# A change to a kernel

A Trainium2 kernel in Tile. Each change is traced through the code before it is run; then its result is given, and at the end why.

## The inputs

From the reference program:

~~~python
kernel_name = 'mk_macaron_d2_jaxref_r4_e44e8f'
~~~

The reference program's inputs, by name, type and shape:

~~~text
L0_attn_x: float32 [2, 2048, 256]
L0_attn_Wq: float32 [256, 256]
L0_attn_Wk: float32 [256, 256]
L0_attn_Wv: float32 [256, 256]
L0_attn_Wff: float32 [256, 256]
L0_attn_bff: float32 [256]
L0_ffn_gate_w: float32 [6, 256]
L0_ffn_gate_b: float32 [6]
L0_ffn_ew1: float32 [6, 256, 256]
L0_ffn_ew2: float32 [6, 256, 256]
L0_ffn_ew3: float32 [6, 256, 256]
L0_ffn_fc1: float32 [256, 256]
L0_ffn_fc2: float32 [256, 256]
L0_ffn_fc3: float32 [256, 256]
L1_attn_w_q: float32 [256, 256]
L1_attn_w_k: float32 [256, 256]
L1_attn_w_v: float32 [256, 256]
L1_attn_w_o: float32 [256, 256]
L1_attn_rel_emb: float32 [65, 16]
L1_ffn_wf: float32 [256, 256]
L1_ffn_uf: float32 [256, 256]
L1_ffn_bf: float32 [256]
L1_ffn_wi: float32 [256, 256]
L1_ffn_ui: float32 [256, 256]
L1_ffn_bi: float32 [256]
L1_ffn_wc: float32 [256, 256]
L1_ffn_uc: float32 [256, 256]
L1_ffn_bc: float32 [256]
L1_ffn_wo: float32 [256, 256]
L1_ffn_uo: float32 [256, 256]
L1_ffn_bo: float32 [256]
L1_ffn_in_c: float32 [256]
~~~

## The kernel

This version passes the check below. Parts that the changes do not touch are left out, as marked.

~~~python
from contextlib import ExitStack
import concourse.bass as bass
import concourse.tile as tile
from concourse import mybir
from concourse.bass import ds, ts
from concourse.bass_types import dram_disjoint_views
from concourse.masks import make_identity
from concourse._compat import with_exitstack
F32 = mybir.dt.float32
AF = mybir.ActivationFunctionType
ALU = mybir.AluOpType
AX = mybir.AxisListType
PSUM = bass.MemoryType.PSUM
DRAM = bass.MemoryType.DRAM
P = 128
B = 2
S = 2048
D = 256
H = 16
DH = 16
NT = B * S
NC = NT // P
TB = 512
NTB = NT // TB
CPB = TB // P
SB = S // TB
NKB = S // P
NE = 6
NF = NE + 1
G = 4
J = 4
# ... lines 32 to 34 left out
MASKED = -1e30
EPS = 1e-5
@with_exitstack
def macaron_kernel(ctx: ExitStack, tc: tile.TileContext, t: dict, out: bass.AP):
    nc = tc.nc
    const = ctx.enter_context(tc.tile_pool(name="const", bufs=1))
    ident = const.tile([P, P], F32, name="ident")
# ... lines 42 to 55 stand in the diff
    def bank():
        return psum.tile([P, TB], F32, name="s")
    def tokens_slot():
        return slots.tile([P, CPB, D], F32, name="b")
    def features_slot():
        return slots.tile([P, 2, TB], F32, name="b")
    def pool(stack, name, bufs=1, side=None):
        return stack.enter_context(
            tc.tile_pool(name=name, bufs=bufs, side=side, reuse_waits="tile")
        )
    class Norm:
        def __init__(self):
            self.mv, self.rstd, self.xn, self.xnT = {}, {}, {}, {}
        def stat(self, b, c):
            if c == 0:
                self.mv[b] = small.tile([P, CPB, 2], F32, name="mv", bufs=NTB)
# ... lines 72 to 74 left out
        def root(self, b):
            ve = small.tile([P, CPB], F32, name="ve")
            nc.gpsimd.tensor_scalar_add(ve, self.mv[b][:, :, 1], EPS)
            self.rstd[b] = small.tile([P, CPB], F32, name="rstd", bufs=NTB)
# ... lines 79 to 83 left out
        def normal(self, b, engine, dst=None):
            self.xn[b] = tokens_slot() if dst is None else dst
            mv, rstd = self.mv.pop(b), self.rstd.pop(b)
            for c in range(CPB):
                engine.tensor_scalar(
                    self.xn[b][:, c, :], x[:, b * CPB + c, :], mv[:, c, 0:1],
                    rstd[:, c : c + 1], ALU.subtract, ALU.mult,
                )
        def turn(self, b):
            self.xnT[b] = features_slot()
            for kc in range(2):
                pt = bank()
                for c in range(CPB):
                    nc.tensor.transpose(pt[:, ts(c, P)], self.xn[b][:, c, ts(kc, P)], ident)
                nc.scalar.copy(self.xnT[b][:, kc, :], pt)
    def load(pool, name, src=None):
        src = t[name] if src is None else src
        w = pool.tile(list(src.shape), F32, name=name)
        nc.sync.dma_start(out=w, in_=src)
# ... lines 103 to 108 stand in the diff
                ps, lhsT=w[:, kc, cols], rhs=rhs[:, kc, :],
                start=start and kc == 0, stop=stop and kc == 1,
            )
    ENGINES = {mybir.EngineType.PE, mybir.EngineType.Activation, mybir.EngineType.DVE}
    HB = NTB // 2
    HC = NC // 2
    NST = 2 * HC + NE - 1
    EW = 3 * D
    dram0 = ctx.enter_context(tc.tile_pool(name="dram0", bufs=1, space=DRAM))
# ... lines 118 to 120 left out
    def moe(w, ws, gate_w, gate_b, rev, tri, iota, z, behind, last, gathered):
        with ExitStack() as s:
            keep = pool(s, "moe_keep")
            sm = pool(s, "moe_sm")
            wk = pool(s, "moe_wk", 3)
            ones = keep.tile([P, P], F32, name="ones")
            nc.vector.memset(ones, 1.0)
            xn, xnT = z.xn, z.xnT
            weight, place, oneh, half, hh = {}, {}, {}, {}, {}
            def norm(b):
                normal(b)
                if b not in xnT:
# ... lines 133 to 136 left out
            def normal(b):
                if b not in xn:
                    z.normal(b, nc.vector, keep.tile([P, CPB, D], F32, name=f"xn{b}"))
            def some(shape, name, dtype=F32):
                return sm.tile(shape, dtype, name=name)
            def route(h):
                full = [P, HC, NE]
                pg = bank()
                for kc in range(2):
                    for j in range(HB):
                        nc.tensor.matmul(
                            pg[rows(j), :], lhsT=gate_w[:, kc, :], rhs=xnT[h * HB + j][:, kc, :],
                            start=kc == 0, stop=kc == 1,
                        )
                lgT = wk.tile([P, TB], F32, name="lgT", bufs=1)
                nc.scalar.copy(lgT, pg)
                pl = bank()
                for c in range(CPB):
                    nc.tensor.transpose(pl[:, ts(c, P)], lgT[:, ts(c, P)], ident)
                prob = some(full, "prob")
                nc.vector.tensor_tensor(
# ... lines 158 to 160 left out
                    ALU.add,
                )
                nc.vector.tensor_scalar_max(prob, prob, -87.0)
                nc.scalar.activation(prob, prob, AF.Exp, scale=-1.0)
                nc.vector.tensor_scalar_add(prob, prob, 1.0)
                nc.vector.reciprocal(prob, prob)
                col = [small.tile([P, HC, 1], F32, name=f"col{i}", bufs=2) for i in range(2)]
# ... lines 168 to 170 left out
                for i in range(2):
                    src = prob if i == 0 else rest
                    m, r = col[i], col[2]
                    nc.vector.tensor_reduce(m[:, :, 0], src, AX.X, ALU.max)
                    nc.vector.tensor_tensor(cand, src, m.to_broadcast(full), ALU.is_equal)
                    nc.vector.tensor_tensor(cand, cand, rev.to_broadcast(full), ALU.mult)
                    nc.vector.tensor_reduce(r[:, :, 0], cand, AX.X, ALU.max)
                    hot = oh[:, ts(i, HC), :]
                    nc.vector.tensor_tensor(hot, cand, r.to_broadcast(full), ALU.is_equal)
                    if i == 0:
                        nc.vector.scalar_tensor_tensor(rest, hot, -2.0, prob, ALU.mult, ALU.add)
                wsum = col[3]
                nc.vector.tensor_tensor(wsum, col[0], col[1], ALU.add)
                nc.vector.tensor_scalar_add(wsum, wsum, 1e-8)
                nc.vector.reciprocal(wsum, wsum)
                for i in range(2):
                    nc.vector.scalar_tensor_tensor(
                        col[i], col[i], 0.5, wsum, ALU.mult, ALU.mult
                    )
                weight[h], oneh[h] = col, oh
            def sort(h):
# ... lines 192 to 196 left out
                nc.tensor.matmul(pc[:, n : 2 * n], lhsT=ones, rhs=flat, start=True, stop=True)
# ... lines 198 to 202 left out
                while d < 2 * HC:
                    old, now = sums
                    nc.vector.tensor_copy(now[:, :d], old[:, :d])
                    nc.vector.tensor_tensor(now[:, d:], old[:, d:], old[:, :-d], ALU.add)
# ... lines 207 to 215 left out
                first = some([P, NE], "first")
# ... lines 217 to 229 left out
                at = place[h] = small.tile([P, 2 * HC], mybir.dt.int32, name="at", bufs=2)
# ... lines 231 to 280 left out
            def experts(h, exi, between):
# ... lines 282 to 317 left out
                def down(i):
# ... lines 319 to 326 left out
                    nc.scalar.copy(y, po[:, 0:D])
                    nc.sync.dma_start(out=results[h][ts(i, P), :], in_=y)
# ... lines 329 to 339 left out
            def combine(h, c):
                for i in range(2):
                    yg = (wk if gathered is None else gathered).tile(
                        [P, D], F32, name="yg", bufs=6 if gathered is None else 12
                    )
                    k = i * HC + c
                    nc.gpsimd.indirect_dma_start(
                        out=yg, out_offset=None, in_=results[h],
                        in_offset=bass.IndirectOffsetOnAxis(ap=place[h][:, k : k + 1], axis=0),
                    )
                    xs = x[:, h * HC + c, :]
                    nc.vector.scalar_tensor_tensor(
                        xs, yg, weight[h][i][:, c, :], xs, ALU.mult, ALU.add
# ... lines 353 to 358 left out
            with tc.manual_schedule(engines={mybir.EngineType.Pool}):
                stats(0)
                stats(1)
                norm(0)
                stats(2)
                norm(1)
# ... lines 365 to 367 left out
                norm(2)
                shared_part(0, 2)
                norm(3)
# ... lines 371 to 385 left out
                norm(4)
                norm(5)
# ... lines 388 to 393 left out
                norm(6)
                norm(7)
# ... lines 396 to 411 left out
                def rest(n):
                    for _ in range(n):
                        c = next(chunks, None)
                        if c is not None:
# ... lines 416 to 423 left out
                down(7)
                rest(4)
                if gathered is None:
                    rest(HC)
            xnT.clear()
            return rest
# ... lines 430 to 436 stand in the diff
            self.mnegs = []
            for n in range(2):
# ... lines 439 to 444 stand in the diff
            self.norm.stat(blk, c)
            if c == CPB - 1:
                self.norm.root(blk)
                self.norm.normal(blk, nc.gpsimd)
                self.add_bias(blk)
        def add_bias(self, blk):
            if self.bias is not None:
                xs = x[:, ts(blk, CPB), :]
                nc.gpsimd.tensor_tensor(xs, xs, self.bias.to_broadcast([P, CPB, D]), ALU.add)
        def ln_transpose(self, b, qc):
            self.norm.turn(b * SB + qc)
            del self.norm.xn[b * SB + qc]
        def xnT(self, b, qc):
            return self.norm.xnT[b * SB + qc]
        def values(self, v, wv, b, qc, half, row):
            w = HV * VW
            nc.gpsimd.memset(v[:, :, w:], 0.0)
            dst = v[:, :, 0:w].rearrange("p k (h d) -> p k h d", d=VW)
            nc.gpsimd.memset(dst[:, :, :, DH:], 1.0)
            pv = bank()
            for c in range(CPB):
                for kc in range(2):
                    nc.tensor.matmul(
                        pv[:, ts(c, P)], lhsT=self.xnT(b, qc)[:, kc, ts(c, P)],
                        rhs=wv[:, kc, ts(half, P)], start=kc == 0, stop=kc == 1,
                    )
            pv = pv.rearrange("p (k h d) -> p k h d", k=CPB, h=HV)
            if row is None:
                nc.scalar.copy(dst[:, :, :, 0:DH], pv)
            else:
                nc.vector.tensor_tensor(
                    dst[:, :, :, 0:DH], pv,
                    row.rearrange("p (o h d) -> p o h d", o=1, h=1)
                    .to_broadcast([P, CPB, HV, DH]), ALU.add,
                )
        def subtract(self, t):
            pm = bank()
            for qb in range(CPB):
                nc.tensor.transpose(
# ... lines 484 to 490 stand in the diff
                nc.scalar.copy(self.o[t], pv)
                return
            part = self.wk.tile([P, TB], F32, name="part", bufs=parts)
            nc.scalar.copy(part[:, q0:], pv[:, q0:])
            o = self.o[t][:, q0:]
            nc.gpsimd.tensor_tensor(o, o, part[:, q0:], ALU.add)
        def divide(self, t, b, qc, g, own):
            if (b, qc) not in self.cn:
                self.cn[b, qc] = (
                    self.wk.tile([P, CPB, D], F32, name="cn") if own else tokens_slot()
                )
            po = bank()
            for qb in range(CPB):
                nc.tensor.transpose(po[:, ts(qb, P)], self.o[t][:, ts(qb, P)], ident)
            po = po.rearrange("p (a j r) -> p a j r", a=CPB, j=J)
            r = self.wk.tile([P, CPB, J, 1], F32, name="r")
            nc.vector.reciprocal(r, po[:, :, :, DH : DH + 1])
            nc.vector.tensor_tensor(
                self.cn[b, qc][:, :, ts(g, J * DH)].rearrange("p a (j d) -> p a j d", j=J),
                po[:, :, :, 0:DH], r.to_broadcast([P, CPB, J, DH]), ALU.mult,
            )
        def outputs_T(self, b, qc):
            self.cT[b, qc] = features_slot()
            for kc in range(2):
                pt = bank()
                for qb in range(CPB):
                    nc.tensor.transpose(
                        pt[:, ts(qb, P)], self.cn[b, qc][:, qb, ts(kc, P)], ident
                    )
                nc.scalar.copy(self.cT[b, qc][:, kc, :], pt)
        def outputs(self, b, qc, half):
            po = bank()
            for c in range(2):
                for kc in range(2):
                    nc.tensor.matmul(
                        po[:, ts(c, D)], lhsT=self.cT[b, qc][:, kc, ts(half * 2 + c, P)],
                        rhs=self.wo[:, kc, :], start=kc == 0, stop=kc == 1,
                    )
            c0 = (b * SB + qc) * CPB
            xs = x[:, ds(c0 + half * 2, 2), :].rearrange("p c d -> p (c d)")
            nc.vector.tensor_tensor(xs, po, xs, ALU.add)
    class Jobs(dict):
        def at(self, step, fn, *args):
            self.setdefault(step, []).append((fn, args))
        def run(self, step):
            for fn, args in self.get(step, ()):
# ... lines 537 to 555 stand in the diff
                z.values(v[b, half][:, ts(qc, CPB), :], wv, b, qc, half, None)
# ... lines 557 to 566 stand in the diff
                ps = bank()
                nc.tensor.matmul(
                    ps, lhsT=q[t][rows(j), ts(qb, P)], rhs=kT[b, g][rows(j), ts(kc, TB)],
                    start=True, stop=True,
                )
                nc.vector.tensor_reduce(mx[t][:, qb * J + j, kc : kc + 1], ps, AX.X, ALU.max)
                if u == NKB - 1 and j == last_j:
                    m = z.mnegs[t % 2].rearrange("p a j r -> p (a j) r")
                    nc.vector.tensor_reduce(m[:, :, DH], mx[t], AX.X, ALU.max, negate=True)
            def exponential(t, kb, j):
                b, qc, g = groups[t]
                st = bank()
                nc.tensor.matmul(
# ... lines 580 to 586 stand in the diff
                pv = bank()
                for j in range(J):
                    h = (g % 2) * J + j
                    nc.tensor.matmul(
                        pv[rows(j), :], lhsT=v[b, g // 2][:, kb, ds(h * VW, 32)],
                        rhs=z.pTs.pop((t, kb, j)), start=True, stop=True,
                    )
# ... lines 594 to 596 left out
            PER = 8
            for t in range(NG):
                at(PER * t + 8, z.subtract, t)
            for b in range(B):
                first = b * SB * G * PER
                for qc in range(SB) if b else ():
                    for c in range(CPB):
                        at(first - 43 + 4 * qc + c, z.ln_stats, b, qc, c)
                    at(first - 37 + 4 * qc, z.ln_transpose, b, qc)
# ... lines 606 to 621 stand in the diff
                    at(PER * t + 20, z.outputs, b, qc, 0)
                    at(PER * t + 20, z.outputs, b, qc, 1)
            for step, fn, *args in tail:
                at(PER * NG + step, fn, *args)
            for step in range(min(jobs), max(jobs) + 1):
                todo = jobs.get(step, [])
                for n in range(2):
                    te, tm = (step - 9) // PER, step // PER
                    ke, um = ((step - 9) % PER) * 2 + n, (step % PER) * 2 + n
                    exps = 0 <= te < NG
                    last_j = 1 if exps else 3
                    for j in range(J):
                        if exps:
                            exponential(te, ke, j)
                        if 0 <= tm < NG:
                            largest(tm, um, (j + 2) % J if exps else j)
                    for fn, args in todo[n * (len(todo) + 1) // 2 :][: (len(todo) + 1 - n) // 2]:
                        fn(*args)
                    unit = 2 * (step - 9) + n - 1
                    if 0 <= unit < NG * NKB:
                        weighted(unit // NKB, unit % NKB)
    def recurrence(w, norm, store, rest, normals, turns):
        with ExitStack() as s:
            keep = pool(s, "rec_keep")
            wk = pool(s, "rec_wk", 2)
            GATES = (("f", AF.Sigmoid), ("i", AF.Sigmoid), ("c", AF.Tanh))
            bias0, c1, c2 = {}, {}, {}
            def first_bias():
                pb = bank()
                for k, (n, _) in enumerate(GATES):
                    for m in range(2):
                        for kc in range(2):
                            nc.tensor.matmul(
                                pb[:, ds(2 * k + m, 1)], lhsT=w[f"u{n}"][:, kc, ts(m, P)],
                                rhs=w["in_c"][:, kc : kc + 1], start=kc == 0, stop=kc == 1,
                            )
                for k, (n, _) in enumerate(GATES):
                    bias0[n] = keep.tile([P, 2], F32, name=f"bias0{n}")
                    nc.vector.tensor_tensor(
                        bias0[n], pb[:, ds(2 * k, 2)], w[f"b{n}"], ALU.add
                    )
            def normal(cb):
                for step in range(2):
                    if step * SB + cb not in norm.xn:
                        norm.stats(step * SB + cb)
                        norm.normal(step * SB + cb, nc.vector)
            def turn(cb):
                for step in range(2):
                    if step * SB + cb not in norm.xnT:
                        norm.turn(step * SB + cb)
                    norm.xn.pop(step * SB + cb)
            def xnT(cb, step):
                return norm.xnT[step * SB + cb]
            def gate(cb, step, m):
                g = {}
                for n, fn in GATES:
                    pg = bank()
                    mm2(pg, w[f"w{n}"], ts(m, P), xnT(cb, step), stop=step == 0)
                    if step == 1:
                        mm2(pg, w[f"u{n}"], ts(m, P), c1[cb], start=False)
                    bias = bias0[n] if step == 0 else w[f"b{n}"]
                    g[n] = wk.tile([P, TB], F32, name=f"g{n}")
                    nc.scalar.activation(g[n], pg, fn, bias=bias[:, m : m + 1])
                state = c1 if step == 0 else c2
                if m == 0:
                    state[cb] = wk.tile([P, 2, TB], F32, name=f"state{step}")
                c = state[cb][:, m, :]
                nc.vector.tensor_tensor(g["i"], g["i"], g["c"], ALU.mult)
                if step == 0:
                    nc.vector.scalar_tensor_tensor(
                        c, g["f"], w["in_c"][:, m : m + 1], g["i"], ALU.mult, ALU.add
                    )
                else:
                    nc.vector.tensor_tensor(c, g["f"], c1[cb][:, m, :], ALU.mult)
                    nc.vector.tensor_tensor(c, c, g["i"], ALU.add)
            def final(cb):
                cu = wk.tile([P, CPB, D], F32, name="cu")
                for half in range(CPB // 2):
                    po = bank()
                    for c in range(2):
                        for kc in range(2):
                            nc.tensor.matmul(
                                po[:, ts(c, D)], lhsT=c2[cb][:, kc, ts(half * 2 + c, P)],
                                rhs=w["uo"][:, kc, :], start=kc == 0, stop=kc == 1,
                            )
                    nc.vector.tensor_tensor(
                        cu[:, ds(half * 2, 2), :], po.rearrange("p (c d) -> p c d", c=2),
                        w["bo"].to_broadcast([P, 2, D]), ALU.add,
                    )
                return cu
            def output(cb, step, half, cu):
                po = bank()
                for c in range(2):
                    for kc in range(2):
                        nc.tensor.matmul(
                            po[:, ts(c, D)], lhsT=xnT(cb, step)[:, kc, ts(half * 2 + c, P)],
                            rhs=w["wo"][:, kc, :], start=kc == 0, stop=kc == 1,
                        )
                hs = wk.tile([P, TB], F32, name="hs", bufs=3)
                nc.vector.tensor_tensor(
                    hs, po, cu[:, ds(half * 2, 2), :].rearrange("p c d -> p (c d)"), ALU.add
                )
                nc.scalar.activation(hs, hs, AF.Tanh)
                ch = (step * SB + cb) * CPB + half * 2
                xs = x[:, ch : ch + 2, :].rearrange("p c d -> p (c d)")
                nc.vector.scalar_tensor_tensor(xs, hs, 0.5, xs, ALU.mult, ALU.add)
                if store:
                    nc.sync.dma_start(out=x_out[:, ds(ch, 2), :], in_=x[:, ds(ch, 2), :])
            def outputs(cb):
                cu = final(cb)
                for step in range(2):
                    for half in range(CPB // 2):
                        output(cb, step, half, cu)
# ... lines 735 to 742 left out
            for cb in range(SB):
                if cb + 1 < SB:
# ... lines 745 to 747 left out
                if cb + 2 < SB:
# ... lines 749 to 751 left out
                if cb + 2 < SB:
                    turn(cb + 2)
                turns(cb)
                gate(cb, 1, 1)
                if cb:
                    outputs(cb - 1)
            outputs(SB - 1)
# ... lines 759 to 770 stand in the diff
            MX = SB + 1
            NBAND = 3
            leads = []
            for n in range(NBAND):
                a_ = z.keep.tile([P, P - BAND + CPB * J * BW], F32, name=f"band{n}")
                nc.gpsimd.memset(a_[:, 0 : P - BAND], 0.0)
                leads.append(a_)
            def tables(b, qc):
# ... lines 779 to 813 stand in the diff
                for qb in range(CPB):
                    nc.tensor.matmul(
                        pr[:, ts(qb, P)], lhsT=q[t][:, ts(qb, P)], rhs=relk,
                        start=True, stop=True,
                    )
                u = wk.tile([P, CPB * J, BAND], F32, name="s2", bufs=4)
                nc.scalar.copy(u.rearrange("p a d -> p (a d)"), pr)
# ... lines 821 to 825 left out
                c = band[t] = lead[t][:, P - BAND :].rearrange(
                    "p (a j k) -> p a j k", a=CPB, j=J
# ... lines 828 to 838 left out
            def largest(t, qb, c, j):
                b, qc, g = groups[t]
                i = qc * CPB + qb
                ps = bank()
                lhsT = q[t][rows(j), ts(qb, P)]
                m = mx[t][:, qb, j]
                def product(cols, c, k0, n):
                    nc.tensor.matmul(
                        ps[:, ds(cols, n)], lhsT=lhsT, rhs=kT[b, c, g][rows(j), ds(k0, n)],
                        start=True, stop=True,
                    )
                if c is not None:
                    n = min(TB, i * P - BAND - c * TB)
# ... lines 852 to 859 left out
                else:
                    if i:
                        product(0, qc - 1, TB - BAND, BAND)
# ... lines 863 to 868 left out
                nc.vector.tensor_tensor_reduce(
                    out=at_, in0=ps[:, lo:BW], in1=at_, scale=1.0, scalar=3.0 * MASKED,
                    op0=ALU.add, op1=ALU.max, accum_out=m[:, qc : qc + 1],
                )
                if qb:
                    nc.vector.tensor_reduce(m[:, qc + 1 : qc + 2], ps[:, ds(BW, n)], AX.X, ALU.max)
                done[t, qb] = done.get((t, qb), 0) + 1
                if done[t, qb] < J:
                    return
                mneg = z.mnegs[t % 2][:, qb]
                nc.vector.tensor_reduce(
                    mneg[:, :, DH], mx[t][:, qb, :, 0 : qc + 1 + (qb > 0)], AX.X, ALU.max,
                    negate=True,
                )
                nc.gpsimd.tensor_tensor(
                    band[t][:, qb], band[t][:, qb],
                    mneg[:, :, DH : DH + 1].to_broadcast([P, J, BW]), ALU.add,
# ... lines 886 to 888 left out
                pd[t] = dramp.tile([CPB * J, P * (BW + 1) + 1], F32, name="pd")
# ... lines 890 to 904 left out
            def exp_bank(t, kb, j):
                if (t, kb, j) not in st:
                    st[t, kb, j] = bank()
                return st[t, kb, j]
            def exp_far(t, kb, j):
                b, qc, g = groups[t]
                qb = kb - qc * CPB
                ps = exp_bank(t, kb, j)
                k = kT[b, kb // CPB, g][rows(j), ts(kb % CPB, P)]
                q0 = 0
                if qb >= -1:
                    q0 = (qb + 1) * P
                    if q0 < TB:
                        nc.tensor.matmul(
                            ps[0 : P - BAND, ds(q0, P)], lhsT=k[:, 0 : P - BAND],
                            rhs=q[t][rows(j), ds(q0, P)], start=True, stop=True,
# ... lines 921 to 923 left out
                if q0 < TB:
# ... lines 925 to 928 left out
            def exp_band(t, kb, j):
                b, qc, g = groups[t]
                qb = kb - qc * CPB
                ps = exp_bank(t, kb, j)
                if qb >= 0:
                    nc.tensor.transpose(ps[:, ts(qb, P)], band[t][:, qb, j, BAND:], ident)
                if qb + 1 < CPB:
                    nc.tensor.transpose(
                        ps[:, ts(qb + 1, P)], lead[t][:, ds(((qb + 1) * J + j) * BW, P)], ident
                    )
            def exp(t, kb, j):
                q0 = max(0, kb - groups[t][1] * CPB) * P
                z.pTs[t, kb, j] = wk.tile([P, TB], F32, name="pT", bufs=8)
                nc.scalar.activation(z.pTs[t, kb, j][:, q0:], st.pop((t, kb, j))[:, q0:], AF.Exp)
            def weighted(t, kb):
                b, qc, g = groups[t]
                q0 = max(0, kb - qc * CPB) * P
                pv = bank()
                for j in range(J):
                    h = (g % 2) * J + j
                    nc.tensor.matmul(
                        pv[rows(j), q0:],
                        lhsT=v[b, kb // CPB, g // 2][:, kb % CPB, ds(h * VW, 32)],
                        rhs=z.pTs.pop((t, kb, j))[:, q0:], start=True, stop=True,
                    )
                z.gather(t, pv, 3, q0)
            def positions_load(t):
                wb[t] = wk.tile([P, CPB, J * BAND], F32, name="s2", bufs=4)
                nc.sync.dma_start(
                    out=wb[t].rearrange("p a (j d) -> p (a j) d", j=J),
# ... lines 959 to 964 left out
            def positions_T(t):
                pw = bank()
                for qb in range(CPB):
                    nc.tensor.transpose(pw[:, ts(qb, P)], wb[t][:, qb, :], ident)
                wT[t] = wk.tile([P, TB], F32, name="s2", bufs=4)
                nc.vector.tensor_copy(wT[t], pw)
            def positions(t):
                pv = bank()
                nc.tensor.matmul(pv, lhsT=relv, rhs=wT[t], start=True, stop=True)
                z.gather(t, pv, 3)
            Ms, Me, Es, Ee, Rs, By = ([] for _ in range(6))
            for n, (b, qc, g) in enumerate(groups):
                size = 2 * (qc + 1)
# ... lines 978 to 985 stand in the diff
                start = Me[-1] + 2
                if n:
                    start = max(start, Ee[-1] + 1)
                Es.append(start)
                Ee.append(start + size - 1)
                Rs.append(start + (3 if size == 2 else 4))
            largest_at, exp_at = Jobs(), Jobs()
            for n, (b, qc, g) in enumerate(groups):
                for i, piece in enumerate(pieces(qc)):
                    largest_at.at(Ms[n] + i // 2, None, n, *piece)
                for i, kb in enumerate(key_blocks(qc)):
                    exp_at.at(Es[n] + i // 2, None, n, kb)
# ... lines 998 to 1027 stand in the diff
                at(Rs[n], positions, n)
                end = max(Rs[n], Ee[n] + 1)
                at(end + 1, z.divide, n, b, qc, g, False)
                if g == G - 1:
                    at(end + 2, z.outputs_T, b, qc)
                    at(end + 3, z.outputs, b, qc, 0)
                    at(end + 4, z.outputs, b, qc, 1)
            for step, fn, *args in tail:
                at(Me[-1] + step, fn, *args)
            ready = []
            for step in range(min(jobs), max(jobs) + 1):
# ... lines 1039 to 1041 left out
                for n in range(2):
                    e = exps[n] if n < len(exps) else None
                    m = maxs[n] if n < len(maxs) else None
                    qb = e[1] - groups[e[0]][1] * CPB if e is not None else -2
                    if -1 <= qb < CPB - 1:
                        for j in range(J):
                            exp_band(*e, j)
                    for j in range(J):
                        if e is not None:
# ... lines 1051 to 1053 left out
                        if m is not None:
                            largest(*m, (j + 2) % J if e is not None else j)
                    if qb == CPB - 1:
                        for j in range(J):
                            exp_band(*e, j)
                            exp(*e, j)
                    for fn, args in todo[n * (len(todo) + 1) // 2 :][: (len(todo) + 1 - n) // 2]:
                        fn(*args)
                    for a_ in ready:
                        weighted(*a_)
                    ready = [e] if e is not None else []
    def load_all(stack, pool_, names):
        return {n: load(pool_, n) for n in names}
    def run_moe(norm, behind, last, clear=False, gathered=None):
        with ExitStack() as s:
# ... lines 1069 to 1073 left out
            for e in range(NE):
                nc.sync.dma_start(out=w[:, :, ts(e, EW)], in_=t["we"][:, :, ts(e, EW)])
# ... lines 1076 to 1083 left out
            return moe(
                w, ws, gate_w, gate_b, rev, tri, iota, norm, behind, last, gathered
            )
    def recurrence_weights(wp):
        return {
            n: load(wp, n)
            for n in (
                "wf", "uf", "wi", "ui", "wc", "uc", "wo", "uo", "bf", "bi", "bc", "bo", "in_c",
            )
        }
    dram1 = ctx.enter_context(tc.tile_pool(name="dram1", bufs=1, space=DRAM))
    dramp = ctx.enter_context(tc.tile_pool(name="dramp", bufs=2, space=DRAM))
    skew = []
    def fill_skew():
        with ExitStack() as s:
# ... lines 1099 to 1102 left out
            for n in range(2):
                u = dram1.tile([CPB * J, P * UW], F32, name=f"skew{n}")
                for m in range(CPB * J):
                    nc.sync.dma_start(out=u[m].rearrange("(r w) -> r w", w=UW), in_=fill)
                skew.append(u)
    def nothing(i):
        pass
    def layernorm_jobs(jobs, norm, b, i):
        for c in range(CPB):
            jobs.at(i + c, norm.stat, b, c)
        jobs.at(i + CPB, norm.root, b)
        jobs.at(i + CPB, norm.normal, b, nc.gpsimd)
        jobs.at(min(i + CPB + 3, NST + 1), norm.turn, b)
    with tc.manual_schedule(engines=ENGINES):
        n0, n1, n2, n3, n4, n5 = (Norm() for _ in range(6))
        with ExitStack() as s:
            wp = pool(s, "wa0")
            ahead = Jobs()
            for b in range(SB):
                layernorm_jobs(ahead, n1, b, HC + 4 + CPB * b)
            run_moe(n0, ahead.run, nothing, clear=True)
            weights = [load(wp, n) for n in ("a0_q", "a0_k", "a0_v", "a0_o", "a0_b")]
# ... lines 1125 to 1128 left out
            tail.append((7, n2.stats, 3))
            attention0(n1, tail, *weights)
        fill_skew()
        with ExitStack() as s:
# ... lines 1133 to 1142 left out
            rest = run_moe(n2, ahead.run, last, gathered=pool(s, "gathered"))
            w1 = ExitStack()
            wp = pool(w1, "w1", side="right")
            a = {n: load(wp, f"a1_{n}") for n in ("q", "k", "v", "o", "rel0_row")}
            relk, relv, kbias = (load(wp, n) for n in ("relk", "relv", "rel0_col"))
            fp = pool(s, "rel")
            relk0, relv0 = load(fp, "relk0"), load(fp, "relv0")
# ... lines 1150 to 1156 stand in the diff
                    n4.stats(cb - 2)
                    n4.normal(cb - 2, nc.vector)
            def turns(cb):
                if cb > 1:
                    n4.turn(cb - 2)
                    n4.xn.pop(cb - 2)
            recurrence(rec, n3, False, rest, normals, turns)
        tail = []
        for i, b in enumerate((0, SB)):
            tail += [(3 + 2 * i, n5.stats, b), (4 + 2 * i, n5.normal, b, nc.vector),
                     (5 + 2 * i, n5.turn, b)]
        attention1(n4, tail, a, relk, relv, kbias, dramp, skew)
        w1.close()
        with ExitStack() as s:
            recurrence(recurrence_weights(pool(s, "wr", side="right")), n5, True, nothing, nothing, nothing)
def _layout(i):
    import numpy as np
# ... lines 1174 to 1183 stand in the diff
    def expert(w1, w3, w2):
        return np.concatenate([kc(w1), kc(w3), kc(w2)], 2)
    ew = zip(i["L0_ffn_ew1"], i["L0_ffn_ew3"], i["L0_ffn_ew2"])
    o["we"] = np.concatenate([expert(*e) for e in ew], 2)
    o["ws"] = expert(i["L0_ffn_fc1"], i["L0_ffn_fc2"], i["L0_ffn_fc3"])
    o["gate_w"] = np.zeros((P, 2, 32), f)
    o["gate_w"][:, :, :NE] = kc(i["L0_ffn_gate_w"])
# ... lines 1191 to 1197 stand in the diff
        o[n] = kc(i[f"L1_ffn_{n}"])
# ... lines 1199 to 1230 stand in the diff
    import concourse.bacc as bacc
    from concourse.bass_utils import run_bass_kernel_spmd
    nc = bacc.Bacc("TRN2", target_bir_lowering=False, num_devices=1)
    laid = _layout({n: np.asarray(a) for n, a in inputs.items()})
    arrays, t = {}, {}
    for n, a in laid.items():
        arrays[f"in_{n}"] = a
        t[n] = nc.dram_tensor(f"in_{n}", a.shape, mybir.dt.from_np(a.dtype), kind="ExternalInput").ap()
# ... lines 1239 to 1242 left out
    return r.results[0]["out_0"].reshape(B, S, D)
~~~

## The check

Each version is built for the chip and then run in the instruction-level simulator with its race detector on. The run must end, and the outputs must be finite and agree with the reference within bounds. A version can fail by a data race, a semaphore race, a deadlock, NaN or inf, wrong values, a read of memory that it has not written, or a refusal by the build. The simulator fills memory that was never written with NaN and refuses most reads of bytes that still belong to an earlier tile. Tile gives a tile its slot at its first write; tiles of one tag take their slots in the order in which the code first writes them, while other ready work may be reordered; a deadlock over slots is found when the kernel is built.

## Change 1, to the kernel above

~~~diff
--- before.py
+++ after.py
@@ -42,14 +42,14 @@
     make_identity(nc, ident)
     mhalf = const.tile([P, CPB], F32, name="mhalf")
     nc.gpsimd.memset(mhalf, -0.5)
-    krow = const.tile([P, 1], F32, name="krow")
+    qrow = const.tile([P, 1], F32, name="qrow")
     xpool = ctx.enter_context(tc.tile_pool(name="xpool", bufs=1))
     x = xpool.tile([P, NC, D], F32, name="x")
     x_in = t["x"].rearrange("(c p) d -> p c d", p=P)
     x_out = out.rearrange("(c p) d -> p c d", p=P)
     for b in range(NTB):
         nc.sync.dma_start(out=x[:, ts(b, CPB), :], in_=x_in[:, ts(b, CPB), :])
-    nc.sync.dma_start(out=krow, in_=t["krow"])
+    nc.sync.dma_start(out=qrow, in_=t["qrow"])
     psum = ctx.enter_context(tc.tile_pool(name="psum", bufs=8, space=PSUM))
     slots = ctx.enter_context(tc.tile_pool(name="slots", bufs=8))
     small = ctx.enter_context(tc.tile_pool(name="small", bufs=3))
@@ -103,6 +103,15 @@
         return w
     def rows(j):
         return slice(32 * j, 32 * j + 32)
+    def spread(dst, src, i):
+        for j in range(J):
+            nc.sync.dma_start(
+                out=dst[32 * j : 32 * j + DH], in_=src[ds(64 * i + DH * j, DH), :]
+            )
+    def pad_keys(dst):
+        n = dst.shape[-1]
+        for j in range(J):
+            nc.sync.dma_start(out=dst[32 * j + DH : 32 * j + 32], in_=t["pads"][j, :, 0:n])
     def mm2(ps, w, cols, rhs, start=True, stop=True):
         for kc in range(2):
             nc.tensor.matmul(
@@ -430,7 +439,7 @@
     HV = H // 2
     VW = DH + 1
     class Pieces:
-        def __init__(self, s, name, norm, weights_o, bias):
+        def __init__(self, s, name, norm, weights_o, bias, queries):
             self.keep = pool(s, name + "_keep")
             self.wk = pool(s, name + "_wk", 2)
             self.norm, self.wo, self.bias = norm, weights_o, bias
@@ -439,6 +448,11 @@
                 m = self.keep.tile([P, CPB, J, 32], F32, name=f"mneg{n}")
                 nc.gpsimd.memset(m, 0.0)
                 self.mnegs.append(m)
+            self.qs = []
+            for n in range(queries):
+                m = self.keep.tile([P, TB], F32, name=f"q{n}")
+                nc.gpsimd.memset(m, 0.0)
+                self.qs.append(m)
             self.cn, self.cT, self.o, self.pTs, self.q = ({} for _ in range(5))
         def ln_stats(self, b, qc, c):
             blk = b * SB + qc
@@ -484,7 +498,9 @@
                     pm[:, ts(qb, P)],
                     self.mnegs[t % 2][:, qb].rearrange("p j r -> p (j r)"), ident,
                 )
-            nc.vector.tensor_tensor(self.q[t], self.q[t], pm, ALU.add)
+            nc.vector.scalar_tensor_tensor(
+                self.q[t], self.q[t], qrow[:, 0:1], pm, ALU.mult, ALU.add
+            )
         def gather(self, t, pv, parts, q0=0):
             if t not in self.o:
                 self.o[t] = self.wk.tile([P, TB], F32, name="o")
@@ -537,19 +553,25 @@
                 fn(*args)
     def attention0(norm, tail, wq, wk_, wv, wo, bff):
         with ExitStack() as s:
-            z = Pieces(s, "a0", norm, wo, bff)
+            z = Pieces(s, "a0", norm, wo, bff, 4)
             kpool = pool(s, "a0_k", side="right")
             vpool = pool(s, "a0_v", side="right")
             wk, q = z.wk, z.q
             groups = [(b, qc, g) for b in range(B) for qc in range(SB) for g in range(G)]
             NG = len(groups)
             kT, v, mx = {}, {}, {}
+            keep_k = [kpool.tile([P, S], F32, name=f"kT{n}") for n in range(5)]
+            for k in keep_k:
+                pad_keys(k)
             def keys(b, g, qc):
-                if qc == 0:
-                    kT[b, g] = kpool.tile([P, S], F32, name="kT", bufs=5)
+                for i in range(2):
+                    kT[b, g + i] = keep_k[(b * G + g + i) % 5]
                 pk = bank()
-                mm2(pk, wk_[:, :, g], slice(None), z.xnT(b, qc))
-                nc.scalar.activation(kT[b, g][:, ts(qc, TB)], pk, AF.Identity, bias=krow)
+                mm2(pk, wk_, ts(g // 2, P), z.xnT(b, qc))
+                packed = wk.tile([P, TB], F32, name="packed")
+                nc.scalar.copy(packed, pk)
+                for i in range(2):
+                    spread(kT[b, g + i][:, ts(qc, TB)], packed, i)
             def vals(b, half, qc):
                 if qc == 0:
                     v[b, half] = vpool.tile([P, NKB, HV * VW + DH - 1], F32, name="v", bufs=3)
@@ -557,10 +579,13 @@
             def queries(t):
                 b, qc, g = groups[t]
                 pq = bank()
-                mm2(pq, wq[:, :, g], slice(None), z.xnT(b, qc))
-                q[t] = wk.tile([P, TB], F32, name="q", bufs=3)
-                nc.scalar.activation(q[t], pq, AF.Copy, scale=1.0 / 16.0)
-                mx[t] = wk.tile([P, CPB * J, SB], F32, name="mx")
+                mm2(pq, wq, ts(g // 2, P), z.xnT(b, qc))
+                packed = wk.tile([P, TB], F32, name="packed")
+                nc.scalar.activation(packed, pq, AF.Copy, scale=1.0 / 16.0)
+                for i in range(2):
+                    q[t + i] = z.qs[(t + i) % 4]
+                    spread(q[t + i], packed, i)
+                    mx[t + i] = wk.tile([P, CPB * J, SB], F32, name="mx", bufs=4)
             def largest(t, u, j):
                 b, qc, g = groups[t]
                 qb, kc = u // SB, u % SB
@@ -580,7 +605,7 @@
                     st, lhsT=kT[b, g][rows(j), ts(kb, P)], rhs=q[t][rows(j), :],
                     start=True, stop=True,
                 )
-                z.pTs[t, kb, j] = wk.tile([P, TB], F32, name="pT", bufs=12)
+                z.pTs[t, kb, j] = wk.tile([P, TB], F32, name="pT", bufs=8)
                 nc.scalar.activation(z.pTs[t, kb, j], st, AF.Exp)
             def weighted(t, kb):
                 b, qc, g = groups[t]
@@ -606,16 +631,16 @@
                 for qc in range(0 if b else SB):
                     norm.xn.pop(qc)
                     at(-1, z.add_bias, qc)
-                for g in range(G):
+                for g in range(0, G, 2):
                     for qc in range(SB):
-                        due = first - 6 + PER * g + qc
-                        at(due if b else (-1 if g < 2 else 2 * g - 1 + qc // 2), keys, b, g, qc)
+                        at(first - 7 + PER * g + qc if b else -1, keys, b, g, qc)
                 for half in range(2):
                     for qc in range(SB):
                         due = first + 1 + 16 * half + qc
                         at(due if b else 6 + half * 2 + qc // 2, vals, b, half, qc)
             for t, (b, qc, g) in enumerate(groups):
-                at(PER * t - 1, queries, t)
+                if t % 2 == 0:
+                    at(PER * t - 2 if t else -1, queries, t)
                 at(PER * t + 18, z.divide, t, b, qc, g, True)
                 if g == G - 1:
                     at(PER * t + 19, z.outputs_T, b, qc)
@@ -759,12 +784,13 @@
             norm.xnT.clear()
     def attention1(norm, tail, w, relk, relv, kbias, dramp, skew):
         with ExitStack() as s:
-            z = Pieces(s, "a1", norm, w["o"], None)
+            z = Pieces(s, "a1", norm, w["o"], None, 6)
             wk, q = z.wk, z.q
             groups = []
             for b in range(B):
                 groups += [(b, 1, g) for g in range(G)]
-                groups += [(b, qc, g) for g in range(G) for qc in (2, 0)]
+                for g in range(0, G, 2):
+                    groups += [(b, qc, g + i) for qc in (2, 0) for i in range(2)]
                 groups += [(b, 3, g) for g in range(G)]
             NG = len(groups)
             kT, v, mx, band, cos, sin, wb, wT, st, pd, lead = ({} for _ in range(11))
@@ -779,35 +805,45 @@
                 for d, n in ((cos, "cos"), (sin, "sin")):
                     d[b, qc] = wk.tile([P, TB], F32, name=n)
                     nc.sync.dma_start(out=d[b, qc], in_=t[n][:, ts(qc, TB)])
-            def rotate(dst, wa, b, qc, bias):
+            def rotate(wa, b, qc, g, bias):
                 pa = bank()
-                mm2(pa, wa, slice(None), z.xnT(b, qc))
+                mm2(pa, wa, ts(g // 2, P), z.xnT(b, qc))
                 xa = wk.tile([P, TB], F32, name="s2", bufs=4)
                 nc.scalar.copy(xa, pa)
                 xb = wk.tile([P, TB], F32, name="s2", bufs=4)
                 nc.vector.stream_shuffle(xb, xa, [i ^ 1 for i in range(32)])
                 e = nc.vector if step < 0 else nc.gpsimd
-                e.tensor_tensor(dst, xa, cos[b, qc], ALU.mult)
+                e.tensor_tensor(xa, xa, cos[b, qc], ALU.mult)
                 e.tensor_tensor(xb, xb, sin[b, qc], ALU.mult)
                 if bias is not None:
                     e.tensor_scalar_add(xb, xb, bias)
-                e.tensor_tensor(dst, dst, xb, ALU.add)
+                e.tensor_tensor(xa, xa, xb, ALU.add)
+                return xa
+            keep_k, packed = {}, {}
+            for qc in range(1, SB):
+                for g in range(G):
+                    keep_k[qc, g] = z.keep.tile([P, TB], F32, name=f"kT{qc}{g}")
+                    pad_keys(keep_k[qc, g])
             def keys(b, qc, g):
-                if qc:
-                    kT[b, qc, g] = wk.tile([P, TB], F32, name="kT", bufs=12)
-                elif g % 2 == 0:
+                if qc == 0:
                     pair = features_slot()
-                    for i in range(2):
-                        kT[b, qc, g + i] = pair[:, i, :]
-                rotate(kT[b, qc, g], w["k"][:, :, g], b, qc, kbias)
+                for i in range(2):
+                    k = kT[b, qc, g + i] = keep_k[qc, g + i] if qc else pair[:, i, :]
+                    if qc == 0:
+                        pad_keys(k)
+                packed[b, qc, g] = rotate(w["k"], b, qc, g, kbias)
+            def keys_out(b, qc, g, i):
+                spread(kT[b, qc, g + i], packed[b, qc, g], i)
             def vals(b, qc, half):
                 v[b, qc, half] = wk.tile([P, CPB, HV * VW + DH - 1], F32, name="v", bufs=8)
                 z.values(v[b, qc, half], w["v"], b, qc, half, w["rel0_row"])
             def queries(t):
                 b, qc, g = groups[t]
-                q[t] = wk.tile([P, TB], F32, name="q", bufs=4)
-                rotate(q[t], w["q"][:, :, g], b, qc, None)
-                mx[t] = wk.tile([P, CPB, J, MX], F32, name="mx")
+                xa = rotate(w["q"], b, qc, g, None)
+                for i in range(2):
+                    q[t + i] = z.qs[(t + i) % 6]
+                    spread(q[t + i], xa, i)
+                    mx[t + i] = wk.tile([P, CPB, J, MX], F32, name="mx", bufs=2)
             def by_position(t):
                 b, qc, g = groups[t]
                 pr = bank()
@@ -978,8 +1014,8 @@
                 start = Me[-1] + 1 if n else 0
                 free = Es[n - NBAND] + (4 if groups[n - NBAND][1] else 2) if n >= NBAND else -9
                 start = max(start, free + 4 - size)
-                if n > 3:
-                    start = max(start, Ee[n - 4] + 2)
+                if n > 5 and n % 2 == 0:
+                    start = max(start, Ee[n - 5] + 4)
                 Ms.append(start)
                 Me.append(start + size - 1)
                 By.append(max(free, start - 3))
@@ -998,30 +1034,34 @@
             jobs = Jobs()
             at = jobs.at
             index = {x_: n for n, x_ in enumerate(groups)}
-            early = [
-                max(Ms[n] - 6, Ee[n - 4] + 1) if n > 3 else Ms[n] - 6 for n in range(NG)
-            ]
+            early = {
+                n: max(Ms[n] - 6, Ee[n - 5] + 1) if n > 5 else Ms[n] - 6 for n in range(0, NG, 2)
+            }
             for n in range(NG):
                 at(Me[n] + 1, z.subtract, n)
-            for n in range(NG):
+            for n in early:
                 at(early[n], queries, n)
             for b in range(B):
                 for qc in range(SB):
                     f = Ms[index[b, max(qc, 1), 0]]
                     done_ = {2: 1, 3: 0}.get(qc)
-                    free = early[index[b, done_, G - 1]] if done_ is not None else f - 12
+                    free = early[index[b, done_, G - 2]] if done_ is not None else f - 12
                     at(max(f - 12, free), tables, b, qc)
                     if b or qc > 1:
                         for c in range(CPB):
-                            at(f - 13 + c, z.ln_stats, b, qc, c)
-                        at(f - 7, z.ln_transpose, b, qc)
-                    for g in range(G):
+                            at(f - 14 + c, z.ln_stats, b, qc, c)
+                        at(f - 8, z.ln_transpose, b, qc)
+                    for g in range(0, G, 2):
                         f = Ms[index[b, max(qc, 1), g]]
-                        at(f - 4 + (qc == 0), keys, b, qc, g)
+                        at(f - 6 + (qc == 0), keys, b, qc, g)
+                        for i in range(2):
+                            last_ = Ee[index[b - 1, SB - 1, g + i]] if b and qc else 0
+                            at(max(f - 6 + (qc == 0), last_ + 1), keys_out, b, qc, g, i)
                     for half in range(2):
-                        at(Es[index[b, max(qc, 1), 2 * half]] - 1 + (qc == 0), vals, b, qc, half)
+                        due = Es[index[b, max(qc, 1), 2 * half]] - 1 + (qc == 0)
+                        at(due if b or qc > 1 or half else -2, vals, b, qc, half)
             for n, (b, qc, g) in enumerate(groups):
-                at(max(By[n], early[n] + 1), by_position, n)
+                at(max(By[n], early[n - n % 2] + 2), by_position, n)
                 at(Rs[n] - 3, positions_load, n)
                 at(Rs[n] - 2, positions_exp, n)
                 at(Rs[n] - 1, positions_T, n)
@@ -1150,7 +1190,6 @@
             def normals(cb):
                 if cb == 1:
                     nc.vector.tensor_scalar_mul(a["q"], a["q"], 0.25)
-                    nc.vector.tensor_tensor(kbias, kbias, krow, ALU.add)
                     nc.vector.tensor_tensor(relk, relk, relk0, ALU.subtract)
                     nc.vector.tensor_tensor(relv, relv, relv0, ALU.subtract)
                 if cb > 1:
@@ -1174,10 +1213,6 @@
     f = np.float32
     def kc(w):
         return np.ascontiguousarray(w.T.reshape(2, P, w.shape[0]).transpose(1, 0, 2))
-    def heads(w):
-        a = np.zeros((P, 2, G, J, 32), f)
-        a[..., :DH] = kc(w).reshape(P, 2, G, J, DH)
-        return a.reshape(P, 2, G, P)
     def col(v):
         return np.ascontiguousarray(v.reshape(2, P).T)
     o = {"x": i["L0_attn_x"].reshape(NT, D)}
@@ -1191,7 +1226,7 @@
     o["gate_b"] = np.broadcast_to(i["L0_ffn_gate_b"], (P, 1, NE))
     o["tri"] = np.triu(np.ones((P, P), f), 1)
     o["iota"] = np.broadcast_to(np.arange(NC + NE - 1, dtype=f), (P, NC + NE - 1))
-    o["a0_q"], o["a0_k"] = heads(i["L0_attn_Wq"]), heads(i["L0_attn_Wk"])
+    o["a0_q"], o["a0_k"] = kc(i["L0_attn_Wq"]), kc(i["L0_attn_Wk"])
     o["a0_v"], o["a0_o"] = kc(i["L0_attn_Wv"]), kc(i["L0_attn_Wff"])
     o["a0_b"] = np.broadcast_to(i["L0_attn_bff"], (P, 1, D))
     for n in ("wf", "uf", "wi", "ui", "wc", "uc", "wo", "uo"):
@@ -1199,32 +1234,32 @@
     for n in ("bf", "bi", "bc", "in_c"):
         o[n] = col(i[f"L1_ffn_{n}"])
     o["bo"] = np.broadcast_to(i["L1_ffn_bo"], (P, 1, D))
-    o["a1_q"], o["a1_k"] = heads(i["L1_attn_w_q"]), heads(i["L1_attn_w_k"])
+    o["a1_q"], o["a1_k"] = kc(i["L1_attn_w_q"]), kc(i["L1_attn_w_k"])
     o["a1_v"], o["a1_o"] = kc(i["L1_attn_w_v"]), kc(i["L1_attn_w_o"])
     rel = i["L1_attn_rel_emb"]
     near = rel[1 : BAND + 1]
     relk, relk0 = np.zeros((P, P), f), np.zeros((P, P), f)
     relv, relv0 = np.zeros((P, P), f), np.zeros((P, P), f)
-    rel0 = np.zeros((P, 1), f)
+    rel0 = np.tile(rel[0], P // DH).reshape(P, 1)
     for j in range(J):
         a = slice(32 * j, 32 * j + DH)
         d = slice(32 * j, 32 * j + BAND)
         relk[a, d], relk0[a, d] = near.T, rel[0][:, None]
         relv[d, a], relv0[d, a] = near, rel[0][None, :]
-        rel0[a, 0] = rel[0]
     o["relk"], o["relk0"], o["relv"], o["relv0"], o["rel0_col"] = relk, relk0, relv, relv0, rel0
     o["a1_rel0_row"] = np.broadcast_to(rel[0], (P, DH))
-    o["krow"] = np.zeros((P, 1), f)
-    o["krow"][DH::32] = 1.0
+    o["pads"] = np.zeros((J, DH, S), f)
+    o["pads"][:, 0] = 1.0
+    o["qrow"] = np.ones((P, 1), f)
+    o["qrow"][DH::32] = 0.0
     o["rev"] = np.broadcast_to(np.arange(NE, 0, -1, dtype=f), (P, 1, NE))
     inv = (f(1.0) / f(10000.0) ** (np.arange(0, DH, 2, dtype=f) / f(DH))).astype(f)
     ang = np.outer(np.arange(S, dtype=f), inv).astype(f)
     for n, fn in (("cos", np.cos), ("sin", np.sin)):
-        a = np.zeros((J, 32, S), f)
-        a[:, :DH] = np.repeat(fn(ang).T, 2, axis=0)
+        a = np.repeat(fn(ang).T, 2, axis=0)
         if n == "sin":
-            a[:, 0:DH:2] *= -1.0
-        o[n] = a.reshape(P, S)
+            a[0:DH:2] *= -1.0
+        o[n] = np.tile(a, (P // DH, 1))
     return {n: np.ascontiguousarray(a) for n, a in o.items()}
 def kernel(**inputs):
     import numpy as np
~~~

### Trace

1. The diff, hunk by hunk.
- `krow` becomes `qrow`, a [P,1] constant loaded by DMA.
- `spread` and `pad_keys` are added: SP-queue DMAs on 16-partition strips.
- `Pieces` gains `queries` persistent tiles `qs`, each zeroed once.
- `subtract` becomes `q*qrow + pm`.
- attention0: persistent `keep_k` (5), tag `packed` (2 slots), paired keys and queries, `mx` with 4 slots, `pT` from 12 to 8, new job steps.
- attention1: new group order, `rotate` returns an `s2` tile, 12 persistent key tiles, `keys_out`, 6 query tiles, new step arithmetic.
- Host: dense q/k weights, tiled `rel0`, `cos` and `sin`, plus `pads` and `qrow`.

2. Are the dense rows sent to the right heads? `mm2(pk, wk_, ts(g // 2, P), ...)` yields 128 features, which are heads 8*(g//2) to 8*(g//2)+7. `spread` copies `src[ds(64 * i + DH * j, DH)]` to rows 32j to 32j+15. For g=2, i=1, j=3 the source starts at 112, which is head 8+7=15. Group 3, j=3 is head 4*3+3=15. The mapping agrees. `np.tile(a, (P // DH, 1))` repeats the 16 rotary rows 8 times, matching this layout, and the shuffle `i ^ 1` stays within a head.

3. Who writes the padding rows of the keys? `pad_keys` sends `t["pads"][j, :, 0:n]`, 16 rows, to 32j+16 to 32j+31. `o["pads"][:, 0] = 1.0` makes row 32j+16 equal to 1 and the rest 0. For qc=0 in attention1 the slot half is padded in `keys` itself. With `spread`, all 128 rows are written before a matmul reads them.

4. Who writes the padding rows of the queries? `nc.gpsimd.memset(m, 0.0)` runs once per tile. `spread(q[t + i], packed, i)` then writes only rows 32j to 32j+15 for each new user. Row 32j+16 is written otherwise only by `subtract`, so a second user finds what the first user's `subtract` left there.

5. What does `subtract` leave? `mneg[:, :, DH]` holds the negated maximum, and the transpose places it in row 32j+16 of `pm`. `qrow[DH::32] = 0.0` covers rows 16, 48, 80 and 112, so there q becomes 0*q + pm = -M. The operand is legal: a [P,1] fp32 SBUF scalar, an SBUF tensor and one PSUM tensor. The product removes the old value at `subtract`, but `largest` of the same group runs before that.

6. Does `largest` see the old row? Both attentions use `lhsT=q[t][rows(j), ts(qb, P)]` over all 32 rows, against a key whose row 16 is 1. With stale value r in the query row, every product is s + r. The measured maximum is M = max(s) + r, and the new row is -(max(s) + r).

7. attention0 by hand, slot 0. At t=0, r=0 and the row becomes -m0. At t=4, queries arrive at step 30 and r=-m0; `largest` gives m4-m0, and `subtract` stores m0-m4. `exponential` then computes exp(s - m4 + m0). Every key of that query has the same extra factor exp(m0), which `divide` cancels through the column of ones. Here the stale row only shifts the softmax, so no wrong ratio follows unless the shifts grow to overflow; score sizes are not printed.

8. Does the same cancellation hold in attention1? There are 6 tiles, so t=6 is the first reuse, with r=-m0 per query row. Near keys go through `tensor_tensor_reduce(out=at_, in0=ps[:, lo:BW], in1=at_, ... op0=ALU.add, op1=ALU.max ...)`. The stored band is therefore s + rel + r. Then `band[t][:, qb] + mneg` gives s + rel + r - (max + r) = s + rel - max, so r drops out.

9. Far keys go through `exp_far`, which multiplies keys by `q[t]` after `subtract`, whose row is -(max + r). Their exponent is s - max - r. Far keys thus carry a factor exp(-r) which band keys lack. For t=6 to 11 that factor is exp(m), with m the old maximum of that query slot. Both kinds enter the same row sum, so division does not cancel it. The part that defines `at_` is left out; the printed add of `mneg` to `band[t]` and the transpose of `band[t]` into the exp bank require it to be the band.

10. Could group 6 escape because it has few far keys? With the new order, groups 4 to 7 are (0,2,0), (0,2,1), (0,0,0), (0,0,1). Group 6 has qc=0, but blocks such as kb=0 still contribute far columns to query blocks from qb=1. Groups 8 and 9 (qc=2) and 12 to 15 (qc=3) reuse tiles 2, 3 and 0 to 3, and most of their keys are far. No printed line clears row 16 between users.

11. Is a query tile overwritten too early? With the printed step arithmetic, Ms[6]=28, Ee[0]=8, Ee[1]=12 and early[6]=max(22, 13)=22. Both old users have finished their exponentials. In attention0, queries at 8t-2 follow group t-3's last exponential at 8t-8, which closes the reuse question for content other than row 16.

12. Can tag `s2` deadlock? Running the recurrence gives Ms[18]=88, Ee[14]=80 and Ee[15]=88. `keys(1,1,2)` comes at 82 and its second `keys_out` at 89, so one of the 4 `s2` slots is held across `positions_load(15)`, `positions_T(15)` and `by_position(18)`. Three slots remain for tiles that are freed shortly. `key_blocks` is left out, so the last read of the old key tile cannot be placed exactly. No certain cycle is shown.

13. Space: in attention0, `pT` gives back 8 KiB and the weights 4 KiB, against about 2 KiB more for queries, 4 KiB for `packed` and 0.5 KiB for `mx`. In attention1, two more query tiles (4 KiB) offset 4 KiB less weight. Growth is not a concern.

14. Weighing: the slot hold in step 12 is possible trouble but unproved. The stale row follows on every schedule from the program order itself, is finite, and changes the far-to-band ratio from attention1's seventh group. Wrong values are the forecast; only very small scores or a loose bound would hide them.

Verdict before the run: it gives wrong values (chance of passing: 12 in 100).

### Result

The version read memory that it had not written, or went out of bounds.

~~~text
RuntimeError: Attempt to read data for sbuf tensor b_27876 (id: 4297) accessed memory that's potentially conflicting with
  - b_26981 (line 61, id: 4132)
~~~

## Trying a fix

The message says that a read of the slot tile `b_27876` met bytes still owned by `b_26981`, a features slot from line 61. In attention1 `keys` takes such a slot for the key pair of qc=0 and fills only padding rows; `keys_out` must fill the rest. With b=0 and g=0, f = Ms[0] = 0, but `else 0` turns `last_ + 1` into 1, so both `keys_out` pairs land at step 1 instead of -6 and -5, after `largest` of group 0 began at step 0. Step 3 missed this; the qc=1 keys slip likewise. A default below every due step mends both. Steps 4 to 9 show a second fault: the stale query row r. Adding `pm` without `qrow` leaves r-(max+r) = -max, which far and band keys share.

~~~diff
--- before.py
+++ after.py
@@ -499,7 +499,5 @@
                     self.mnegs[t % 2][:, qb].rearrange("p j r -> p (j r)"), ident,
                 )
-            nc.vector.scalar_tensor_tensor(
-                self.q[t], self.q[t], qrow[:, 0:1], pm, ALU.mult, ALU.add
-            )
+            nc.vector.tensor_tensor(self.q[t], self.q[t], pm, ALU.add)
         def gather(self, t, pv, parts, q0=0):
             if t not in self.o:
@@ -1056,5 +1054,5 @@
                         at(f - 6 + (qc == 0), keys, b, qc, g)
                         for i in range(2):
-                            last_ = Ee[index[b - 1, SB - 1, g + i]] if b and qc else 0
+                            last_ = Ee[index[b - 1, SB - 1, g + i]] if b and qc else -9
                             at(max(f - 6 + (qc == 0), last_ + 1), keys_out, b, qc, g, i)
                     for half in range(2):
~~~

With -9, `keys_out` of b=0, g=0 runs at -6 and -5, directly behind its `keys` in the job lists, so group 0 reads whole tiles. All other due steps stay, and `packed` is held for less time, so slot pressure should not rise. The plain add makes row 16 exactly -max for every user of a query tile. `qrow` stays loaded but unread, at no new space. A further fault in the left-out lines remains possible. Chance of passing: 80 in 100.

The patched version passed the check.

The pass bears out the earlier `keys_out` steps, which cure the fault without added order; it was not run on a chip. No run tested the plain add alone, which takes back one line of the change and leaves `qrow` and its DMA to be removed. "exactly -max" holds only up to fp32 rounding. That `b_27876` is the key pair was inferred before the run, with `pieces` left out; the pass supports it, since the patch moves the fill of no other slot tile.

## Why change 1 failed

The check's description decides: the simulator refuses most reads of bytes that still belong to an earlier tile. By its own dependencies Tile makes a read wait for the writes of its bytes that precede it in program order, not for those that follow it, so a spread issued later cannot hold back `largest`. Before the change `rotate` wrote each group's keys whole inside `keys`, so no second step could fall behind. On a chip too those matmuls would use an old tile's data as keys.

For the query row, a term cancels in a softmax only if every key of that query carries it. Before the change each query tile was written whole, with zeros in row 32j+16.

The trace in hindsight. Step 3 went wrong: "all 128 rows are written before a matmul reads them". It established who writes the rows, not at which step. Putting b=0 into the printed `last_` line and comparing with Ms[0] would have shown it. Step 12 evaluated that expression only for b=1, where its 82 and 89 recount correctly.

Steps 4 to 10 describe a second fault that the printed lines support but no run showed: the first run stopped on the read, and the patched version changes both lines at once. It would first matter at group 6, long after step 0. Step 14 ranked it first because the earlier read had not been traced.

To carry over. When a change splits a tile's fill into separately scheduled jobs, evaluate each job's step for every batch, the first one and the default branch of every conditional included, and compare it with the first reader's step.
